# A change to a kernel

A Trainium2 kernel in raw Bass. Each change is traced through the code before it is run; then its result is given, and at the end why.

## The inputs

From the reference program:

~~~python
kernel_name = 'mk_prb_d2_jaxref_r8_d1cbe7'
~~~

The reference program's inputs, by name, type and shape:

~~~text
L0_attn_tokens: float32 [8, 512, 128]
L0_attn_wq: float32 [8, 128, 64]
L0_attn_wk: float32 [8, 128, 64]
L0_attn_wv: float32 [8, 128, 64]
L0_attn_wo: float32 [8, 64, 128]
L0_attn_w_lr: float32 [128, 2]
L0_attn_w_target: float32 [128, 128]
L0_attn_w_gates: float32 [128, 8]
L0_attn_rms_w: float32 [128]
L0_ffn_gate_w: float32 [16, 128]
L0_ffn_gate_bias: float32 [16]
L0_ffn_w1: float32 [16, 64, 128]
L0_ffn_w2: float32 [16, 128, 64]
L0_ffn_w3: float32 [16, 64, 128]
L0_ffn_ws1: float32 [64, 128]
L0_ffn_ws2: float32 [128, 64]
L0_ffn_ws3: float32 [64, 128]
L1_attn_Wq: float32 [128, 128]
L1_attn_Wk: float32 [128, 128]
L1_attn_Wv: float32 [128, 128]
L1_attn_Wo: float32 [128, 128]
L1_ffn_Wqkv: float32 [6, 128, 3072]
L1_ffn_q_scale: float32 [6, 64]
L1_ffn_k_scale: float32 [6, 64]
L1_ffn_Wo: float32 [6, 1024, 128]
L1_ffn_ln_g: float32 [6, 128]
L1_ffn_ln_b: float32 [6, 128]
L1_ffn_W1: float32 [6, 128, 682]
L1_ffn_b1: float32 [6, 682]
L1_ffn_W2: float32 [6, 341, 128]
L1_ffn_b2: float32 [6, 128]
~~~

## The kernel

This version passes the check below. Parts that the changes do not touch are left out, as marked.

~~~python
from contextlib import ExitStack
import numpy as np
import concourse.bass as bass
from concourse import mybir
F32 = mybir.dt.float32
BF16 = mybir.dt.bfloat16
ALU = mybir.AluOpType
ACT = mybir.ActivationFunctionType
AX = mybir.AxisListType
P = 128
D = 128
B, N = 8, 512
T = N // P
NEG = -1.0e30
BANKS, BANK = 8, 512
H0, E0 = 8, 64
PAIRS0 = H0 * E0 // P
EXPERTS, INTER, GROUPS, TOPK, TOPG = 16, 64, 4, 4, 2
CH0 = EXPERTS * INTER // P
H1, E1 = 16, 8
HG = 4
DEPTH, HL, EL, WIN = 6, 16, 64, 32
INNER = HL * EL
PAIRSL = INNER // P
DI = int(D * 4 * 2 / 3)
CW = [114, 114, 113]
QK_SCALE = 8.0
LN_EXP = "natural_log_exp_and_others"
TINY = 2.0 ** 24
LN_TINY_HALF = 12.0 * float(np.log(2.0))
class Steps:
    def __init__(self, sem, keys, past=()):
        self.sem, self.keys, self.past = sem, list(keys), set(past)
        self.at = {k: n + 1 for n, k in enumerate(self.keys)}
        self.n = len(self.keys)
        assert len(self.at) == self.n
        self.sent = 0
    def prime(self, eng):
        if self.n:
            eng.sem_inc(self.sem, self.n)
    def value(self, it, key):
        return (it + 1) * self.n + self.at[key]
    def before(self, it, key):
        return it * self.n + self.at[key]
    def wait(self, eng, it, key):
        if key not in self.past:
            eng.wait_ge(self.sem, self.value(it, key))
    def wait_before(self, eng, it, key):
        if key not in self.past:
            eng.wait_ge(self.sem, self.before(it, key))
    def done(self, ins, key):
        assert self.keys[self.sent % self.n] == key, (key, self.keys[self.sent % self.n])
        self.sent += 1
        ins.then_inc(self.sem, 1)
def settle(eng, passed):
    eng.sem_inc(passed, 1)
class Ring:
    def __init__(self, filled, slots, banks=BANKS):
        self.steps = Steps(filled, [key for key, _ in slots])
        self.banks = banks
        self.index = {key: n for n, (key, _) in enumerate(slots)}
        self.readers = [r for _, r in slots]
    def bank(self, key):
        return self.index[key] % self.banks
    def take(self, pe, it, key):
        n = self.index[key]
        if n >= self.banks:
            for steps, k in self.readers[n - self.banks]:
                steps.wait(pe, it, k)
        else:
            last = max(m for m in range(len(self.readers)) if m % self.banks == n % self.banks)
            for steps, k in self.readers[last]:
                steps.wait_before(pe, it, k)
        return self.bank(key)
    def full(self, eng, it, key):
        self.steps.wait(eng, it, key)
        return self.bank(key)
class Chain:
    def __init__(self, eng, sem, n):
        self.eng, self.sem, self.n, self.sent = eng, sem, n, 0
    def link(self, it, ins):
        ins.then_inc(self.sem, 1)
        self.sent += 1
        self.eng.wait_ge(self.sem, it * self.n + self.sent)
    def end(self):
        assert self.sent == self.n, self.sent
        self.sent = 0
def units_of(heads):
    return [(h, i) for h in range(heads) for i in range(T)]
TURN_LAG, PV_LAG = 4, 6
PROBS, PROBTS = 6, 3
SUMS = 8
# ... lines 93 to 101 left out
SCORE_HEADS = [(0, 3), (3, 6), (6, 9), (9, 12), (12, 14), (14, 16)]
def project(t):
    return [("qk", t, j) for j in range(4)] + [("v", t, j) for j in range(2)]
def turn(t):
    return [("t", t, j) for j in range(4)]
def score(t):
    return [("s", t, g) for g in range(len(SCORE_HEADS))]
def turn_probs(t):
    return [("pt", t, k) for k in range(4)] + ([("pp", t)] if t else [])
def output(t):
    return [("o", t, n) for n in range(2)]
def hidden_chunks():
    return [(a, c) for c in range(3) for a in ("gate", "up")]
BODY = (project(0) + turn_probs(3) + project(1) + output(3) + turn(0) + [("y",)] + score(0)
        + project(2) + turn(1) + [("xt",)] + turn_probs(0) + score(1) + output(0)
        + project(3) + turn(2) + [("xn",)] + turn_probs(1) + score(2) + output(1) + hidden_chunks()
        + turn(3) + turn_probs(2) + score(3) + output(2) + [("y2",)])
TAIL = turn_probs(3) + output(3) + [("y",), ("xt",), ("xn",)] + hidden_chunks() + [("y2",)]
TRIPS = DEPTH * B
class Shared:
    def __init__(self, nc, ctx):
        def sb(name, shape, dt=F32):
            return ctx.enter_context(nc.sbuf_tensor(name, shape, dt))
        self.ident = sb("ident", [P, P])
        self.identb = sb("identb", [P, P], BF16)
        self.maskc = sb("maskc", [P, P], BF16)
        self.maskw = sb("maskw", [P, WIN + P], BF16)
        self.eps5 = sb("eps5", [P, 1])
        self.epst = sb("epst", [P, 1])
        self.lnt = sb("lnt", [P, 1])
        self.state = sb("state", [P, B + 1, N + 1])
        self.psum = [ctx.enter_context(nc.psum_tensor(f"psum{b}", [P, BANK], F32)) for b in range(BANKS)]
def pass0(nc, io, sh, ctx):
    ident, identb, maskc, state, psum = sh.ident, sh.identb, sh.maskc, sh.state, sh.psum
    eps5, epst = sh.eps5, sh.epst
    def sb(name, shape, dt=F32):
        return ctx.enter_context(nc.sbuf_tensor(name, shape, dt))
    def sem(name):
        return ctx.enter_context(nc.semaphore(name))
    def steps(name, keys):
        return Steps(sem(name), keys)
    GR = H0 + EXPERTS
# ... lines 144 to 155 left out
    x, xn, tn = (sb(n, [P, T, D]) for n in ("x", "xn", "tn"))
# ... lines 157 to 186 left out
    maxed = steps("maxed", units)
    turned_v = steps("turned_v", [u for u in units if u[1] % 2 == 0])
    inverted = steps("inverted", units)
    moved = steps("moved", ["tT", "sig", "comb", "x1", "sum"])
    gated = steps("gated", range(CH0 + 1))
    rooted = steps("rooted", ["rstd", "rrms", "rstd1"])
# ... lines 193 to 196 left out
    exped = steps("exped", units)
    turned_s = steps("turned_s", [u for u in units if u[1] % 2 == 1])
# ... lines 199 to 220 left out
    ring = Ring(sem("filled"), slots, BANKS - 2)
# ... lines 222 to 224 left out
    def chunk(c):
        return P if c < CH0 else INTER
# ... lines 227 to 229 left out
    ALL_LOADED = 16 * (len(loads) + 7)
    ALL_MADE = 9
    with nc.Block() as block:
        @block.sync
        def _(sp):
            for dst, name in loads:
                sp.dma_start(dst[tuple(slice(None) for _ in dst.shape)], io[name]).then_inc(const_loaded, 16)
            sp.dma_start(wgr[:, 0:H0], io["wgates"]).then_inc(const_loaded, 16)
            sp.dma_start(wgr[:, H0:GR], io["wroute"]).then_inc(const_loaded, 16)
            sp.dma_start(gbias[:, :], io["gbias"].partition_broadcast(P)).then_inc(const_loaded, 16)
            sp.dma_start(tie16[:, :, :], io["tie16"].partition_broadcast(P)).then_inc(const_loaded, 16)
            sp.dma_start(tie4[:, :, :], io["tie4"].partition_broadcast(P)).then_inc(const_loaded, 16)
            sp.dma_start(w2[:, 0:CH0, :], io["w2"]).then_inc(const_loaded, 16)
            sp.dma_start(w2[0:INTER, CH0, :], io["ws2"]).then_inc(const_loaded, 16)
            sp.sem_inc(stored, 16)
            with sp.Fori(0, B) as it:
                moved.wait_before(sp, it, "x1")
                settle(sp, passed)
                sp.dma_start(x[:, :, :], io["x"][bass.ds(it, 1)].rearrange("s (t p) d -> p (s t) d", p=P)
                             ).then_inc(x_loaded, 16)
                moved.wait(sp, it, "sum")
                settle(sp, passed)
                sp.dma_start(io["sums"][bass.ds(it, 1)].rearrange("s (t p) d -> p (s t) d", p=P), sumout[:, :, :]
                             ).then_inc(stored, 16)
            sp.wait_ge(stored, 16 * B + 16)
        @block.gpsimd
        def _(pool):
            for dst, value in ((eps5[:, :], 1e-5), (epst[:, :], float(np.finfo(np.float32).eps)),
                               (sh.lnt[:, :], LN_TINY_HALF), (qz[:, :, :], 0.0),
                               (v1z[:, :, :, :], 0.0), (state[:, :, :], 0.0)):
                nc.gpsimd.memset(dst, value).then_inc(const_made, 1)
            pool.wait_ge(const_loaded, ALL_LOADED)
            nc.gpsimd.tensor_copy(identb[:, :], ident[:, :]).then_inc(const_made, 1)
            nc.gpsimd.tensor_copy(maskc[:, :], maskc_f[:, :]).then_inc(const_made, 1)
            nc.gpsimd.tensor_copy(sh.maskw[:, :], maskw_f[:, :]).then_inc(const_made, 1)
            scaled.prime(pool)
            def causal(it, tag, heads):
                for n, (h, i) in enumerate(units_of(heads)):
                    p = prob[:, n % PROBS, 0:(i + 1) * P]
                    inverted.wait(pool, it, (tag, n))
                    settle(pool, passed)
                    r = rsum[:, n % SUMS:n % SUMS + 1]
                    if tag == "a":
                        ins = nc.gpsimd.tensor_scalar(p, p, r, sig[:, i, h:h + 1], ALU.mult, ALU.mult)
                    else:
                        ins = nc.gpsimd.tensor_scalar(p, p, r, None, ALU.mult)
                    scaled.done(ins, (tag, n))
            with pool.Fori(0, B) as it:
                moved.wait(pool, it, "sig")
                causal(it, "a", H0)
                causal(it, "b", H1)
# ... lines 281 to 286 left out
            def take(it, key):
                return psum[ring.take(pe, it, key)]
            def turn4(it, key, src):
                ps = take(it, key)
                for t in range(T):
                    last = nc.tensor.transpose(ps[:, t * P:(t + 1) * P], src(t), ident[:, :])
                ring.steps.done(last, key)
            def product(it, key, lhsT, rhs, m=P):
                ps = take(it, key)
                ring.steps.done(nc.tensor.matmul(ps[0:m, :], lhsT, rhs, start=True, stop=True), key)
# ... lines 297 to 406 left out
            def full(it, key):
                return psum[ring.full(act, it, key)]
            def rsqrt(it, key, out, tmp, src, scale, eps):
                chain.link(it, nc.scalar.activation(tmp, src, ACT.Ln, bias=eps[:, 0:1], scale=scale))
                rooted.done(nc.scalar.activation(out, tmp, ACT.Exp, scale=-0.5), key)
            def copy(it, key, dst, src=None, scale=1.0):
                ps = full(it, key)
                copied.done(nc.scalar.activation(dst, ps[:, :] if src is None else src(ps), ACT.Copy, scale=scale),
                            key if key not in names else names[key])
            names = {"xt": "xnT", "x1t": "x1T"}
            def spread_head(it, h):
                spread.done(nc.scalar.activation(qz1[:, h % HG, :], qT1[:, :], ACT.Copy, scale=headmask[:, h:h + 1]), h)
# ... lines 419 to 483 left out
        def _(dve):
# ... lines 485 to 489 left out
            V = nc.vector
            def full(it, key):
                return psum[ring.full(dve, it, key)]
# ... lines 493 to 521 left out
            def gates(it):
                copied.wait(dve, it, "gr")
                chain.link(it, V.tensor_scalar(sig[:, :, :], egr[:, :, :], 1.0, None, ALU.add))
                moved.done(V.reciprocal(sig[:, :, :], sig[:, :, :]), "sig")
# ... lines 526 to 601 left out
                moved.done(V.tensor_tensor(sumout[:, :, :], ps[:, :].rearrange("p (t d) -> p t d", t=T), x1[:, :, :],
                                           ALU.add), "sum")
                chain.end()
def pass1(nc, io, sh, ctx):
    buf = Buffers(nc, ctx)
    transformer(nc, io, sh, buf, ctx, BODY)
    transformer(nc, io, sh, buf, ctx, TAIL)
WK = WIN + P
class Buffers:
    def __init__(self, nc, ctx):
        def sb(name, shape, dt=F32):
            return ctx.enter_context(nc.sbuf_tensor(name, shape, dt))
        self.wqkv, self.wol = sb("wqkv", [P, 3 * INNER]), sb("wol", [P, PAIRSL, D])
        self.w1l, self.w2l = sb("w1l", [P, 2 * DI]), sb("w2l", [P, 3, D])
        self.b1l = sb("b1l", [P, 2, 3])
        self.lng, self.lnb, self.b2l = sb("lng", [P, 1]), sb("lnb", [P, 1]), sb("b2l", [P, 1])
        self.qks = sb("qks", [P, 2, EL])
        self.rot = sb("rot", [P, 4, T, EL])
        self.rots = sb("rots", [P, 4, T, EL])
        self.xw = sb("xw", [P, N + 1])
        self.xm = sb("xm", [P, N + 1])
        self.sq = sb("sq", [P, 2, BANK])
        self.ss, self.ssc = sb("ss", [P, 2 * HL]), sb("ssc", [P, 2, 2 * HL])
        self.lns, self.rn = sb("lns", [P, 2 * HL]), sb("rn", [P, 2, 2 * HL])
        self.cosd, self.sind = sb("cosd", [P, 2, 4, BANK]), sb("sind", [P, 2, 4, BANK])
        self.qk = sb("qk", [P, 4, BANK])
        self.qzl = sb("qzl", [P, 2, HL, P])
        self.kTl = sb("kTl", [P, PAIRSL, N])
        self.vl = sb("vl", [P, T, INNER])
        self.negmaxl = sb("negmaxl", [P, 2, HL])
        self.probl = sb("probl", [P, 2, HL, WK])
        self.pT = sb("pT", [P, HL, P])
        self.pP = sb("pP", [P, HL, WIN])
        self.suml, self.rs = sb("suml", [P, 2, HL]), sb("rs", [P, 2, HL])
        self.oTl = sb("oTl", [P, PAIRSL, N])
        self.stats, self.mv = sb("statsl", [P, T, 6]), sb("mvl", [P, T, 2])
        self.lnv, self.rstd = sb("lnvl", [P, T]), sb("rstdl", [P, T])
        self.x2, self.x2T = sb("x2", [P, T, D]), sb("x2T", [P, N])
        self.gel, self.hf = sb("gel", [P, 2, N]), sb("hf", [P, 3, N])
        self.qkv_loaded, self.o_loaded, self.ffn_loaded, self.rot_loaded, self.made = (
            ctx.enter_context(nc.semaphore(n)) for n in ("qkv_loaded", "o_loaded", "ffn_loaded", "rot_loaded", "made"))
def transformer(nc, io, sh, buf, ctx, order):
    last_part = order is TAIL
    ident, identb, maskw, state, psum = sh.ident, sh.identb, sh.maskw, sh.state, sh.psum
    wqkv, wol, w1l, w2l, b1l, lng, lnb, b2l = buf.wqkv, buf.wol, buf.w1l, buf.w2l, buf.b1l, buf.lng, buf.lnb, buf.b2l
    qks, rot, rots, xw, xm, sq, ss, ssc = buf.qks, buf.rot, buf.rots, buf.xw, buf.xm, buf.sq, buf.ss, buf.ssc
    lns, rn, cosd, sind, qk, qzl, kTl, vl = buf.lns, buf.rn, buf.cosd, buf.sind, buf.qk, buf.qzl, buf.kTl, buf.vl
    negmaxl, probl, pT, pP, suml, rs, oTl, stats = buf.negmaxl, buf.probl, buf.pT, buf.pP, buf.suml, buf.rs, buf.oTl, buf.stats
    mv, lnv, rstd, x2, x2T, gel, hf, qkv_loaded = buf.mv, buf.lnv, buf.rstd, buf.x2, buf.x2T, buf.gel, buf.hf, buf.qkv_loaded
    o_loaded, ffn_loaded, rot_loaded, made = buf.o_loaded, buf.ffn_loaded, buf.rot_loaded, buf.made
    def sem(name):
        return ctx.enter_context(nc.semaphore(name + ("_tail" if last_part else "")))
    def steps(name, keys, rest=lambda key: False):
        if not last_part:
            return Steps(sem(name), keys)
        return Steps(sem(name), [k for k in keys if rest(k)], [k for k in keys if not rest(k)])
    every, of_last = (lambda key: True), (lambda key: key[0] == T - 1)
    pieces = [(t, j) for t in range(T) for j in range(4)]
    groups = [(t, g) for t in range(T) for g in range(len(SCORE_HEADS))]
    fetched = steps("fetched", ["xw"])
    scaled = sem("scaled")
    summed_rot = steps("summed_rot", pieces)
    rotated = steps("rotated", pieces)
    weighed = steps("weighed", groups)
    parts = steps("parts", pieces)
    summed = steps("summed", pieces)
    clamped = steps("clamped", range(T))
    maxed = steps("maxedl", groups)
    weigh_order = [T - 1, *range(T - 1)]
    turned_v = steps("turned_vl", [(t, k) for t in weigh_order for k in (0, 2)], of_last)
    inverted = steps("invertedl", groups)
    mid = steps("mid", ["xm"], every)
    ffn = steps("ffn", ["var", "x2", "x2T"], every)
    hidden = steps("hidden", range(3), every)
    left = steps("left", ["state"], every)
    squared = steps("squared", pieces)
    vcopied = steps("vcopied", [(t, j) for t in range(T) for j in range(2)])
    rooted = steps("rootedl", [0, 1, 2, "ffn", 3], lambda key: key == "ffn")
    tcopied = steps("tcopied", pieces)
    exped = steps("expedl", groups)
    turned_s = steps("turned_sl", [(t, k) for t in weigh_order for k in ([1, 3] + (["pp"] if t else []))], of_last)
    ocopied = steps("ocopied", [(t, j) for t in weigh_order for j in range(2)], of_last)
    gelued = steps("gelued", range(3), every)
    link, rlink, passed = sem("linkl"), sem("rlinkl"), sem("passedl")
    def readers(key):
        kind, at = key[0], key[1:]
        if kind == "qk":
            return [(squared, at)]
        if kind == "v":
            return [(vcopied, at)]
        if kind == "t":
            return [(tcopied, at)]
        if kind == "s":
            return [(exped, at)]
        if kind == "pt":
            return [(turned_s if at[1] % 2 else turned_v, at)]
        if kind == "pp":
            return [(turned_s, (at[0], "pp"))]
        if kind == "o":
            return [(ocopied, at)]
        if kind == "y":
            return [(mid, "xm")]
        if kind == "xt":
            return [(ffn, "x2")]
        if kind == "xn":
            return [(ffn, "x2T")]
        if kind == "gate":
            return [(gelued, at[0])]
        if kind == "up":
            return [(hidden, at[0])]
        return [(left, "state")]
    ring = Ring(sem("filledl"), [(key, readers(key)) for key in order])
    def wait_scored(steps, eng, it, t, key):
        if t == T - 1:
            steps.wait_before(eng, it, key)
        else:
            steps.wait(eng, it, key)
    rest_at = lambda l, s: bass.ds((s + B - 1) % B + 1 - (l * B + s + TRIPS - 1) // TRIPS, 1)
    rest_loads = lambda l, s: (l * B + s + B - 1) // B + 1
    def keys0(t):
        return (t * P - WIN, 0) if t else (0, WIN)
    with nc.Block() as block:
        @block.sync
        def _(sp):
            def load_output(layer):
                sp.dma_start(wol[:, :, :], io["wol"][layer].rearrange("l (c p) d -> p (l c) d", p=P)).then_inc(o_loaded, 16)
            def load_ffn(layer):
                sp.dma_start(w1l[:, :], io["w1l"][layer].rearrange("l p n -> p (l n)")).then_inc(ffn_loaded, 16)
                for dst, name in ((lng, "lng"), (lnb, "lnb"), (b2l, "b2l")):
                    sp.dma_start(dst[:, :], io[name][layer].rearrange("l p -> p l")).then_inc(ffn_loaded, 16)
                at = 0
                for c, m in enumerate(CW):
                    sp.dma_start(w2l[0:m, c, :], io["w2l"][layer][:, at:at + m, :].rearrange("l p d -> p (l d)")
                                 ).then_inc(ffn_loaded, 16)
                    for a in range(2):
                        sp.dma_start(b1l[0:m, a, c:c + 1], io["b1l"][layer][:, a * DI + at:a * DI + at + m]
                                     .rearrange("l p -> p l")).then_inc(ffn_loaded, 16)
                    at += m
            if last_part:
                return
            sp.dma_start(rot[:, :, :, :], io["rot"]).then_inc(rot_loaded, 16)
            load_output(slice(0, 1))
            load_ffn(slice(0, 1))
            with sp.Fori(0, DEPTH) as l:
                it = l * B
                one = bass.ds(l, 1)
                ring.steps.wait_before(sp, it, ("v", T - 1, 1))
                settle(sp, passed)
                sp.dma_start(wqkv[:, :], io["wqkv"][one].rearrange("l p n -> p (l n)")).then_inc(qkv_loaded, 16)
                sp.wait_ge(scaled, l * 4 + 4)
                settle(sp, passed)
                sp.dma_start(qks[:, 0, :], io["qs"][one].to_broadcast([P, EL])).then_inc(qkv_loaded, 16)
                sp.dma_start(qks[:, 1, :], io["ks"][one].to_broadcast([P, EL])).then_inc(qkv_loaded, 16)
                ring.steps.wait(sp, it, ("y",))
                settle(sp, passed)
                load_output(one)
                left.wait(sp, it, "state")
                settle(sp, passed)
                load_ffn(one)
        FFN_LOADS = 4 + 3 * 3
        @block.gpsimd
        def _(pool):
            if last_part:
                return
            for s in (summed_rot, rotated, weighed):
                s.prime(pool)
            pool.sem_inc(scaled, 4)
            nc.gpsimd.memset(qzl[:, :, :, :], 0.0).then_inc(made, 1)
            for dst in (xm[:, :], probl[:, 1, :, :], vl[:, T - 2:T, :], oTl[:, :, :]):
                nc.gpsimd.memset(dst, 0.0).then_inc(made, 1)
            nc.gpsimd.tensor_copy(xw[:, :], state[:, 0, :]).then_inc(fetched.sem, 1)
            pool.wait_ge(rot_loaded, 16)
            def work(it, s, key):
                kind, at = key[0], key[1:]
                if kind == "qk":
                    t, j = at
                    parts.wait(pool, it, at)
                    summed_rot.done(nc.gpsimd.tensor_tensor(cosd[:, t % 2, j, :], cosd[:, t % 2, j, :],
                                                            sind[:, t % 2, j, :], ALU.add), at)
                elif kind == "v" and at[1] == 1:
                    t = at[0]
                    rooted.wait(pool, it, t)
                    for j in range(4):
                        if t:
                            ring.steps.wait(pool, it, ("t", t - 1, j))
                        else:
                            ring.steps.wait_before(pool, it, ("t", T - 1, j))
                        summed_rot.wait(pool, it, (t, j))
                        rotated.done(nc.gpsimd.tensor_tensor(
                            qk[:, j, :].rearrange("p (h c) -> p h c", c=EL),
                            cosd[:, t % 2, j, :].rearrange("p (h c) -> p h c", c=EL),
                            rn[:, t % 2, 8 * j:8 * j + 8].unsqueeze(2).to_broadcast([P, 8, EL]), ALU.mult), (t, j))
                    if t == T - 1:
                        left.wait_before(pool, it, "state")
                        ring.steps.wait(pool, it, key)
                        settle(pool, passed)
                        fetched.done(nc.gpsimd.tensor_copy(
                            xw[:, :], state[:, bass.ds((s + 1) % B, 1), :].rearrange("p s n -> p (s n)")), "xw")
                elif kind == "s":
                    t, g = at
                    a, b = SCORE_HEADS[g]
                    _, c0 = keys0(t)
                    inverted.wait(pool, it, at)
                    p = probl[:, t % 2, a:b, c0:WK]
                    weighed.done(nc.gpsimd.tensor_tensor(
                        p, p, rs[:, t % 2, a:b].unsqueeze(2).to_broadcast([P, b - a, WK - c0]), ALU.mult), at)
            with pool.Fori(0, DEPTH) as l:
                pool.wait_ge(qkv_loaded, l * 48 + 48)
                parts.wait_before(pool, l * B, pieces[-1])
                for a in range(2):
                    scale = qks[:, a, :].rearrange("p (two c) -> p two c", two=2)
                    for b, own in ((2 * a, scale), (2 * a + 1, scale[:, ::-1, :])):
                        nc.gpsimd.tensor_tensor(
                            rots[:, b, :, :].rearrange("p t (two c) -> p t two c", two=2),
                            rot[:, b, :, :].rearrange("p t (two c) -> p t two c", two=2),
                            own.unsqueeze(1).to_broadcast([P, T, 2, EL // 2]), ALU.mult).then_inc(scaled, 1)
                with pool.Fori(0, B) as s:
                    it = l * B + s
                    for key in order:
                        work(it, s, key)
        @block.tensor
        def _(pe):
            ring.steps.prime(pe)
            pe.wait_ge(made, 5)
            def fill(it, l, s, key):
                ps = psum[ring.take(pe, it, key)]
                kind, at = key[0], key[1:]
                t = at[0] if at else 0
                if kind in ("qk", "v"):
                    col = (4 if kind == "v" else 0) * BANK + at[1] * BANK
                    last = nc.tensor.matmul(ps[:, :], xw[:, t * P:(t + 1) * P], wqkv[:, col:col + BANK],
                                            start=True, stop=True)
                elif kind == "t":
                    rotated.wait(pe, it, at)
                    for c in range(4):
                        last = nc.tensor.transpose(ps[:, c * P:(c + 1) * P], qk[:, at[1], c * P:(c + 1) * P], ident[:, :])
                elif kind == "s":
                    if at[1] == 0:
                        tcopied.wait(pe, it, (t, 3))
                    heads = range(*SCORE_HEADS[at[1]])
                    k0, c0 = keys0(t)
# ... lines 843 to 845 left out
                                     start=True, stop=False, skip_group_check=True)
                    for n, h in enumerate(heads):
                        last = nc.tensor.matmul(blocks[:, n, c0:WK], qzl[:, t % 2, h, :],
                                                kTl[:, h // 2, k0:(t + 1) * P],
                                                start=False, stop=(n == len(heads) - 1), skip_group_check=True)
                elif kind == "pt":
                    wait_scored(weighed, pe, it, t, (t, next(g for g, (a, b) in enumerate(SCORE_HEADS) if b >= 4 * at[1] + 4)))
                    for c in range(4):
                        last = nc.tensor.transpose(ps[:, c * P:(c + 1) * P], probl[:, t % 2, 4 * at[1] + c, WIN:WK], ident[:, :])
                elif kind == "pp":
                    settle(pe, passed)
                    for h in range(HL):
                        last = nc.tensor.transpose(ps[0:WIN, h * WIN:(h + 1) * WIN], probl[0:WIN, t % 2, h, 0:WIN],
                                                   ident[0:WIN, 0:WIN])
                elif kind == "o":
                    if at[1] == 0:
                        turned_v.wait(pe, it, (t, 2))
                        turned_s.wait(pe, it, (t, "pp" if t else 3))
                        wait_scored(vcopied, pe, it, t, (t, 1))
                    for n, h in enumerate(range(8 * at[1], 8 * at[1] + 8)):
                        half, col = slice(64 * (h % 2), 64 * (h % 2) + 64), n // 2 * P
                        last = nc.tensor.matmul(ps[half, col:col + P], vl[:, t, h * EL:(h + 1) * EL], pT[:, h, :],
                                                start=(n < 2), stop=(t == 0), skip_group_check=True)
                    for n, h in enumerate(range(8 * at[1], 8 * at[1] + 8) if t else ()):
                        half, col = slice(64 * (h % 2), 64 * (h % 2) + 64), n // 2 * P
# ... lines 871 to 873 left out
                elif kind == "y":
                    pe.wait_ge(o_loaded, rest_loads(l, s) * 16)
                    ocopied.wait(pe, it, (T - 1, 1))
                    for c in range(PAIRSL):
                        last = nc.tensor.matmul(ps[:, :], wol[:, c, :], oTl[:, c, :],
                                                start=(c == 0), stop=(c == PAIRSL - 1))
                elif kind == "xt":
                    pe.wait_ge(ffn_loaded, rest_loads(l, s) * (16 * FFN_LOADS))
                    mid.wait(pe, it, "xm")
                    for c in range(T):
                        last = nc.tensor.transpose(ps[:, c * P:(c + 1) * P], xm[:, c * P:(c + 1) * P], ident[:, :])
                elif kind == "xn":
                    ffn.wait(pe, it, "x2")
                    for c in range(T):
                        last = nc.tensor.transpose(ps[:, c * P:(c + 1) * P], x2[:, c, :], ident[:, :])
                elif kind in ("gate", "up"):
                    if key == ("gate", 0):
                        ffn.wait(pe, it, "x2T")
                    col = (DI if kind == "gate" else 0) + sum(CW[:t])
                    last = nc.tensor.matmul(ps[0:CW[t], :], w1l[:, col:col + CW[t]], x2T[:, :], start=True, stop=True)
                else:
                    hidden.wait(pe, it, 2)
                    for c, m in enumerate(CW):
                        last = nc.tensor.matmul(ps[:, :], w2l[0:m, c, :], hf[0:m, c, :], start=(c == 0), stop=(c == 2))
# ... lines 898 to 902 left out
            with pe.Fori(0, DEPTH) as l:
                with pe.Fori(0, B) as s:
                    it = l * B + s
                    pe.wait_ge(qkv_loaded, l * 48 + 48)
                    fetched.wait_before(pe, it, "xw")
                    for key in order:
                        fill(it, l, s, key)
        @block.scalar
        def _(act):
            for s in (squared, vcopied, rooted, tcopied, exped, turned_s, ocopied, gelued):
                s.prime(act)
            act.wait_ge(made, 5)
            chain = Chain(act, rlink, 1 if last_part else T + 1)
            nc.scalar.preload_act_table_set(LN_EXP)
            def read(it, l, s, key):
                kind, at = key[0], key[1:]
                t = at[0] if at else 0
                if kind in ("up", "y2", "y", "xn") or (kind == "pt" and at[1] % 2 == 0):
                    return
                ps = psum[ring.full(act, it, key)]
                if kind == "qk":
                    parts.wait(act, it, at)
                    n = 4 * t + at[1]
                    if n >= 2:
                        summed.wait(act, it, pieces[n - 2])
                    else:
                        summed.wait_before(act, it, pieces[n - 2])
                    squared.done(nc.scalar.activation(sq[:, n % 2, :], ps[:, :], ACT.Square), at)
                elif kind == "v":
                    vcopied.done(nc.scalar.copy(vl[:, t, BANK * at[1]:BANK * (at[1] + 1)], ps[:, :]), at)
                    if at[1] == 1:
                        clamped.wait(act, it, t)
                        chain.link(it, nc.scalar.activation(lns[:, :], ssc[:, t % 2, :], ACT.Ln))
                        rooted.done(nc.scalar.activation(rn[:, t % 2, :], lns[:, :], ACT.Exp, scale=-0.5,
                                                         bias=sh.lnt[:, 0:1]), t)
                elif kind == "t":
                    src = ps[:, :].rearrange("p (c n) -> p c n", n=P)
                    if at[1] < 2:
                        dst = qzl[:, t % 2, 8 * at[1]:8 * at[1] + 8, :].rearrange("p (c two) n -> p c two n", two=2)
                        nc.scalar.copy(dst[0:EL, :, 0, :], src[0:EL, :, :])
                        last = nc.scalar.copy(dst[EL:P, :, 1, :], src[EL:P, :, :])
                    else:
                        last = nc.scalar.copy(kTl[:, 4 * at[1] - 8:4 * at[1] - 4, t * P:(t + 1) * P], src)
                    tcopied.done(last, at)
                elif kind == "s":
                    maxed.wait(act, it, at)
                    _, c0 = keys0(t)
                    for n, h in enumerate(range(*SCORE_HEADS[at[1]])):
                        last = nc.scalar.activation(probl[:, t % 2, h, c0:WK], ps[:, n * WK + c0:(n + 1) * WK], ACT.Exp,
                                                    bias=negmaxl[:, t % 2, h:h + 1], accum_out=suml[:, t % 2, h:h + 1])
                    exped.done(last, at)
                elif kind == "pt":
                    turned_s.done(nc.scalar.copy(pT[:, 4 * at[1]:4 * at[1] + 4, :], ps[:, :].rearrange("p (h n) -> p h n", n=P)), at)
                elif kind == "pp":
                    turned_s.done(nc.scalar.copy(pP[P - WIN:P, :, :], ps[0:WIN, :].rearrange("p (h n) -> p h n", n=WIN)), (t, "pp"))
                elif kind == "o":
                    ocopied.done(nc.scalar.copy(oTl[:, 4 * at[1]:4 * at[1] + 4, t * P:(t + 1) * P],
                                                ps[:, :].rearrange("p (c n) -> p c n", n=P)), at)
                elif kind == "xt":
                    ffn.wait(act, it, "var")
                    chain.link(it, nc.scalar.activation(lnv[:, :], mv[:, :, 1], ACT.Ln, bias=sh.eps5[:, 0:1]))
                    rooted.done(nc.scalar.activation(rstd[:, :], lnv[:, :], ACT.Exp, scale=-0.5), "ffn")
                elif kind == "gate":
                    if t == 0:
                        act.wait_ge(ffn_loaded, rest_loads(l, s) * (16 * FFN_LOADS))
                    if t == 2:
                        hidden.wait(act, it, 0)
                    m = CW[t]
                    gelued.done(nc.scalar.activation(gel[0:m, t % 2, :], ps[0:m, :], ACT.Gelu, bias=b1l[0:m, 1, t:t + 1]), t)
                    if t == 2:
                        nc.scalar.preload_act_table_set(LN_EXP)
# ... lines 974 to 982 left out
                        read(it, l, s, key)
                    chain.end()
        @block.vector
        def _(dve):
            for s in (parts, summed, clamped, maxed, turned_v, inverted, mid, ffn, hidden, left):
                s.prime(dve)
            dve.wait_ge(made, 5)
            V = nc.vector
            chain = Chain(dve, link, LINKS1)
            HALF = D // 2
            def unshift(ins_of, it_rows=((0, HALF, 0), (HALF, D, 1))):
                for a, b, d in it_rows:
                    last = ins_of(a, b, d)
                return last
            def sum_squares(it, piece):
                squared.wait(dve, it, piece)
                j = piece[1]
                summed.done(V.tensor_reduce(ss[:, 8 * j:8 * j + 8], sq[:, j % 2, :].rearrange("p (h c) -> p h c", c=EL),
                                            AX.X, ALU.add), piece)
            def invert(it, t, g):
                a, b = SCORE_HEADS[g]
                exped.wait(dve, it, (t, g))
                inverted.done(V.reciprocal(rs[:, t % 2, a:b], suml[:, t % 2, a:b]), (t, g))
            def read(it, l, s, key):
                kind, at = key[0], key[1:]
                t = at[0] if at else 0
                if kind == "v" and at[1] == 0:
                    sum_squares(it, (t, 3))
                    summed.wait(dve, it, (t, 3))
                    clamped.done(V.tensor_scalar(ssc[:, t % 2, :], ss[:, :], 1e-24, TINY, ALU.max, ALU.mult), t)
                if kind in ("v", "t", "pp", "o", "gate") or (kind == "pt" and at[1] % 2):
                    return
                ps = psum[ring.full(dve, it, key)]
                if kind == "qk":
                    j = at[1]
                    if t >= 2:
                        rotated.wait(dve, it, (t - 2, j))
                    else:
                        rotated.wait_before(dve, it, (t + 2, j))
                    table = 2 * (j // 2)
                    heads = ps[:, :].rearrange("p (h two c) -> p h two c", two=2, c=EL // 2)
# ... lines 1024 to 1033 left out
                    a, b = SCORE_HEADS[at[1]]
                    nh = b - a
                    blocks = ps[:, 0:nh * WK].rearrange("p (h k) -> p h k", k=WK)
                    maxed.done(V.tensor_reduce(negmaxl[:, t % 2, a:b], blocks[:, :, c0:WK], AX.X, ALU.max, negate=True), at)
                    if at[1]:
                        invert(it, t, at[1] - 1)
                elif kind == "pt":
                    turned_v.done(V.tensor_copy(pT[:, 4 * at[1]:4 * at[1] + 4, :], ps[:, :].rearrange("p (h n) -> p h n", n=P)), at)
                elif kind == "y":
                    mid.done(unshift(lambda a, b, d: V.tensor_tensor(
                        xm[a:b, d:N + d], ps[a:b, :], state[a:b, rest_at(l, s), d:N + d].rearrange("p s n -> p (s n)"),
                        ALU.add)), "xm")
                elif kind == "xt":
# ... lines 1047 to 1052 left out
                    ffn.done(last, "var")
                    ffn.wait(dve, it, "var")
                    rooted.wait(dve, it, "ffn")
                    for c in range(T):
                        last = V.tensor_scalar(x2[:, c, :], ps[:, c * P:(c + 1) * P], mv[:, c, 0:1], rstd[:, c:c + 1],
# ... lines 1058 to 1061 left out
                    ffn.done(V.tensor_scalar(x2T[:, :], ps[:, :], lng[:, 0:1], lnb[:, 0:1], ALU.mult, ALU.add), "x2T")
                elif kind == "up":
                    m = CW[t]
                    gelued.wait(dve, it, t)
                    hidden.done(V.scalar_tensor_tensor(out=hf[0:m, t, :], in0=ps[0:m, :], scalar=b1l[0:m, 0, t:t + 1],
                                                       in1=gel[0:m, t % 2, :], op0=ALU.add, op1=ALU.mult), t)
# ... lines 1068 to 1077 left out
            with dve.Fori(0, DEPTH) as l:
                with dve.Fori(0, B) as s:
                    it = l * B + s
                    dve.wait_ge(scaled, l * 4 + 8)
                    for key in order:
                        read(it, l, s, key)
                        if key[0] == "s" and key[2] == len(SCORE_HEADS) - 1:
                            invert(it, *key[1:])
                    chain.end()
def pass2(nc, io, sh, ctx):
    ident, state, psum = sh.ident, sh.state, sh.psum
    def sb(name, shape, dt=F32):
        return ctx.enter_context(nc.sbuf_tensor(name, shape, dt))
    def sem(name):
        return ctx.enter_context(nc.semaphore(name))
    xf, sums, out = sb("xf", [P, N]), sb("sums_in", [P, T, D]), sb("outs", [P, T, D])
    straight, turned, added, loaded, stored, passed = (sem(n) for n in ("straight", "turned", "added", "loaded",
                                                                         "stored2", "passed2"))
    tokens = "s (t p) d -> p (s t) d"
    with nc.Block() as block:
        @block.sync
        def _(sp):
            sp.sem_inc(stored, 16)
            with sp.Fori(0, B) as s:
                sp.wait_ge(added, s + 1)
                settle(sp, passed)
                sp.dma_start(sums[:, :, :], io["sums"][bass.ds(s, 1)].rearrange(tokens, p=P)).then_inc(loaded, 16)
                sp.wait_ge(added, s + 2)
                settle(sp, passed)
                sp.dma_start(io["out"][bass.ds(s, 1)].rearrange(tokens, p=P), out[:, :, :]).then_inc(stored, 16)
            sp.wait_ge(stored, 16 * B + 16)
        @block.scalar
        def _(act):
            with act.Fori(0, B) as s:
                act.wait_ge(turned, s + 1)
                one = bass.ds(s, 1)
                nc.scalar.copy(xf[0:D // 2, :], state[0:D // 2, one, 0:N].rearrange("p s n -> p (s n)"))
                nc.scalar.copy(xf[D // 2:D, :], state[D // 2:D, one, 1:N + 1].rearrange("p s n -> p (s n)")
                               ).then_inc(straight, 1)
        @block.tensor
        def _(pe):
            pe.sem_inc(turned, 1)
            with pe.Fori(0, B) as s:
                pe.wait_ge(straight, s + 1)
                pe.wait_ge(added, s + 1)
                for t in range(T):
                    last = nc.tensor.transpose(psum[0][:, t * P:(t + 1) * P], xf[:, t * P:(t + 1) * P], ident[:, :])
                last.then_inc(turned, 1)
        @block.vector
        def _(dve):
            dve.sem_inc(added, 1)
            with dve.Fori(0, B) as s:
                dve.wait_ge(turned, s + 2)
                dve.wait_ge(loaded, s * 16 + 16)
                dve.wait_ge(stored, s * 16 + 16)
                nc.vector.tensor_tensor(out[:, :, :], psum[0][:, :].rearrange("p (t d) -> p t d", t=T), sums[:, :, :],
                                        ALU.add).then_inc(added, 1)
# ... lines 1135 to 1138 left out
        sh = Shared(nc, ctx)
# ... lines 1140 to 1160 left out
def masks():
    q, k = np.arange(P)[:, None], np.arange(P)[None, :]
    causal = np.where(k <= q, 0.0, NEG)
    r = np.arange(WIN + P)[None, :] - WIN
    window = np.where((r <= q) & (q <= r + WIN), 0.0, NEG)
    return causal.astype(np.float32), window.astype(np.float32)
def kernel(**inputs):
# ... lines 1168 to 1177 left out
    up = lambda w, shared: np.concatenate([w.reshape(EXPERTS * INTER, D), shared], 0).T
# ... lines 1179 to 1196 left out
    io = {k[3:]: nc.dram_tensor(k, v.shape, mybir.dt.from_np(v.dtype), kind="ExternalInput").ap()
          for k, v in arrays.items()}
    io["out"] = nc.dram_tensor("out", (B, N, D), F32, kind="ExternalOutput").ap()
    io["sums"] = nc.dram_tensor("sums", (B, N, D), F32, kind="Internal").ap()
# ... lines 1201 to 1204 left out
~~~

## The check

Each version is built for the chip and then run in the instruction-level simulator with its race detector on. The run must end, and the outputs must be finite and agree with the reference within bounds. A version can fail by a data race, a semaphore race, a deadlock, NaN or inf, wrong values, a read of memory that it has not written, or a refusal by the build. The simulator fills memory that was never written with NaN and refuses most reads of bytes that still belong to an earlier tile.

## Change 1, to the kernel above

~~~diff
--- before.py
+++ after.py
@@ -112,11 +112,15 @@
     return [("o", t, n) for n in range(2)]
 def hidden_chunks():
     return [(a, c) for c in range(3) for a in ("gate", "up")]
-BODY = (project(0) + turn_probs(3) + project(1) + output(3) + turn(0) + [("y",)] + score(0)
-        + project(2) + turn(1) + [("xt",)] + turn_probs(0) + score(1) + output(0)
-        + project(3) + turn(2) + [("xn",)] + turn_probs(1) + score(2) + output(1) + hidden_chunks()
-        + turn(3) + turn_probs(2) + score(3) + output(2) + [("y2",)])
-TAIL = turn_probs(3) + output(3) + [("y",), ("xt",), ("xn",)] + hidden_chunks() + [("y2",)]
+def mix(a, b):
+    at = [((n + 0.5) / len(x), key) for x in (a, b) for n, key in enumerate(x)]
+    return [key for _, key in sorted(at, key=lambda p: p[0])]
+BODY = (turn(3) + mix(project(0), turn_probs(2)) + mix(score(3), output(2))
+        + turn(0) + mix(project(1), turn_probs(3)) + mix(score(0), output(3)) + [("y",)]
+        + turn(1) + mix(project(2), [("xt",)] + turn_probs(0)) + mix(score(1), output(0) + [("xn",)])
+        + turn(2) + mix(project(3), turn_probs(1)) + mix(score(2), output(1) + hidden_chunks()) + [("y2",)])
+OF_LAST = (turn(3) + turn_probs(2) + score(3) + output(2) + turn_probs(3) + output(3)
+           + [("y",), ("xt",), ("xn",)] + hidden_chunks() + [("y2",)])
 TRIPS = DEPTH * B
 class Shared:
     def __init__(self, nc, ctx):
@@ -605,7 +609,7 @@
 def pass1(nc, io, sh, ctx):
     buf = Buffers(nc, ctx)
     transformer(nc, io, sh, buf, ctx, BODY)
-    transformer(nc, io, sh, buf, ctx, TAIL)
+    transformer(nc, io, sh, buf, ctx, OF_LAST)
 WK = WIN + P
 class Buffers:
     def __init__(self, nc, ctx):
@@ -641,7 +645,7 @@
         self.qkv_loaded, self.o_loaded, self.ffn_loaded, self.rot_loaded, self.made = (
             ctx.enter_context(nc.semaphore(n)) for n in ("qkv_loaded", "o_loaded", "ffn_loaded", "rot_loaded", "made"))
 def transformer(nc, io, sh, buf, ctx, order):
-    last_part = order is TAIL
+    last_part = order is OF_LAST
     ident, identb, maskw, state, psum = sh.ident, sh.identb, sh.maskw, sh.state, sh.psum
     wqkv, wol, w1l, w2l, b1l, lng, lnb, b2l = buf.wqkv, buf.wol, buf.w1l, buf.w2l, buf.b1l, buf.lng, buf.lnb, buf.b2l
     qks, rot, rots, xw, xm, sq, ss, ssc = buf.qks, buf.rot, buf.rots, buf.xw, buf.xm, buf.sq, buf.ss, buf.ssc
@@ -651,37 +655,39 @@
     o_loaded, ffn_loaded, rot_loaded, made = buf.o_loaded, buf.ffn_loaded, buf.rot_loaded, buf.made
     def sem(name):
         return ctx.enter_context(nc.semaphore(name + ("_tail" if last_part else "")))
-    def steps(name, keys, rest=lambda key: False):
-        if not last_part:
-            return Steps(sem(name), keys)
-        return Steps(sem(name), [k for k in keys if rest(k)], [k for k in keys if not rest(k)])
-    every, of_last = (lambda key: True), (lambda key: key[0] == T - 1)
+    def steps(name, step_of):
+        found = lambda keys: [x for x in map(step_of, keys) if x is not None]
+        keys = found(order)
+        return Steps(sem(name), keys, set(found(BODY)) - set(keys))
+    def place(*kinds, only=lambda where: True):
+        return lambda key: key[1:] if key[0] in kinds and only(key[1:]) else None
+    def last_of(kind, step):
+        return lambda key: step if key[0] == kind else None
     pieces = [(t, j) for t in range(T) for j in range(4)]
-    groups = [(t, g) for t in range(T) for g in range(len(SCORE_HEADS))]
-    fetched = steps("fetched", ["xw"])
+    fetched = steps("fetched", lambda key: "xw" if key == ("v", T - 1, 1) else None)
     scaled = sem("scaled")
-    summed_rot = steps("summed_rot", pieces)
-    rotated = steps("rotated", pieces)
-    weighed = steps("weighed", groups)
-    parts = steps("parts", pieces)
-    summed = steps("summed", pieces)
-    clamped = steps("clamped", range(T))
-    maxed = steps("maxedl", groups)
-    weigh_order = [T - 1, *range(T - 1)]
-    turned_v = steps("turned_vl", [(t, k) for t in weigh_order for k in (0, 2)], of_last)
-    inverted = steps("invertedl", groups)
-    mid = steps("mid", ["xm"], every)
-    ffn = steps("ffn", ["var", "x2", "x2T"], every)
-    hidden = steps("hidden", range(3), every)
-    left = steps("left", ["state"], every)
-    squared = steps("squared", pieces)
-    vcopied = steps("vcopied", [(t, j) for t in range(T) for j in range(2)])
-    rooted = steps("rootedl", [0, 1, 2, "ffn", 3], lambda key: key == "ffn")
-    tcopied = steps("tcopied", pieces)
-    exped = steps("expedl", groups)
-    turned_s = steps("turned_sl", [(t, k) for t in weigh_order for k in ([1, 3] + (["pp"] if t else []))], of_last)
-    ocopied = steps("ocopied", [(t, j) for t in weigh_order for j in range(2)], of_last)
-    gelued = steps("gelued", range(3), every)
+    summed_rot = steps("summed_rot", place("qk"))
+    rotated = Steps(sem("rotated"), [] if last_part else pieces, pieces if last_part else ())
+    weighed = steps("weighed", place("s"))
+    parts = steps("parts", place("qk"))
+    summed = steps("summed", place("qk"))
+    clamped = steps("clamped", lambda key: key[1] if key[0] == "v" and key[2] == 0 else None)
+    maxed = steps("maxedl", place("s"))
+    turned_v = steps("turned_vl", place("pt", only=lambda where: where[1] % 2 == 0))
+    inverted = steps("invertedl", place("s"))
+    mid = steps("mid", last_of("y", "xm"))
+    ffn = Steps(sem("ffn"), ["var", "x2", "x2T"])
+    hidden = steps("hidden", lambda key: key[1] if key[0] == "up" else None)
+    left = steps("left", last_of("y2", "state"))
+    squared = steps("squared", place("qk"))
+    vcopied = steps("vcopied", place("v"))
+    rooted = steps("rootedl", lambda key: "ffn" if key[0] == "xt" else key[1] if key[0] == "v" and key[2] == 1 else None)
+    tcopied = steps("tcopied", place("t"))
+    exped = steps("expedl", place("s"))
+    turned_s = steps("turned_sl", lambda key: (key[1], "pp") if key[0] == "pp" else
+                     key[1:] if key[0] == "pt" and key[2] % 2 else None)
+    ocopied = steps("ocopied", place("o"))
+    gelued = steps("gelued", lambda key: key[1] if key[0] == "gate" else None)
     link, rlink, passed = sem("linkl"), sem("rlinkl"), sem("passedl")
     def readers(key):
         kind, at = key[0], key[1:]
@@ -711,11 +717,8 @@
             return [(hidden, at[0])]
         return [(left, "state")]
     ring = Ring(sem("filledl"), [(key, readers(key)) for key in order])
-    def wait_scored(steps, eng, it, t, key):
-        if t == T - 1:
-            steps.wait_before(eng, it, key)
-        else:
-            steps.wait(eng, it, key)
+    def wait_made(steps, eng, it, key, before):
+        (steps.wait_before if before else steps.wait)(eng, it, key)
     rest_at = lambda l, s: bass.ds((s + B - 1) % B + 1 - (l * B + s + TRIPS - 1) // TRIPS, 1)
     rest_loads = lambda l, s: (l * B + s + B - 1) // B + 1
     def keys0(t):
@@ -761,16 +764,9 @@
         FFN_LOADS = 4 + 3 * 3
         @block.gpsimd
         def _(pool):
-            if last_part:
-                return
             for s in (summed_rot, rotated, weighed):
                 s.prime(pool)
             pool.sem_inc(scaled, 4)
-            nc.gpsimd.memset(qzl[:, :, :, :], 0.0).then_inc(made, 1)
-            for dst in (xm[:, :], probl[:, 1, :, :], vl[:, T - 2:T, :], oTl[:, :, :]):
-                nc.gpsimd.memset(dst, 0.0).then_inc(made, 1)
-            nc.gpsimd.tensor_copy(xw[:, :], state[:, 0, :]).then_inc(fetched.sem, 1)
-            pool.wait_ge(rot_loaded, 16)
             def work(it, s, key):
                 kind, at = key[0], key[1:]
                 if kind == "qk":
@@ -782,10 +778,7 @@
                     t = at[0]
                     rooted.wait(pool, it, t)
                     for j in range(4):
-                        if t:
-                            ring.steps.wait(pool, it, ("t", t - 1, j))
-                        else:
-                            ring.steps.wait_before(pool, it, ("t", T - 1, j))
+                        ring.steps.wait(pool, it, ("t", (t - 1) % T, j))
                         summed_rot.wait(pool, it, (t, j))
                         rotated.done(nc.gpsimd.tensor_tensor(
                             qk[:, j, :].rearrange("p (h c) -> p h c", c=EL),
@@ -805,6 +798,14 @@
                     p = probl[:, t % 2, a:b, c0:WK]
                     weighed.done(nc.gpsimd.tensor_tensor(
                         p, p, rs[:, t % 2, a:b].unsqueeze(2).to_broadcast([P, b - a, WK - c0]), ALU.mult), at)
+            if last_part:
+                for key in order:
+                    work(0, 0, key)
+                return
+            for dst in (qzl[:, :, :, :], xm[:, :], qk[:, :, :], kTl[:, :, :], probl[:, :, :, :], vl[:, :, :], oTl[:, :, :]):
+                nc.gpsimd.memset(dst, 0.0).then_inc(made, 1)
+            nc.gpsimd.tensor_copy(xw[:, :], state[:, 0, :]).then_inc(fetched.sem, 1)
+            pool.wait_ge(rot_loaded, 16)
             with pool.Fori(0, DEPTH) as l:
                 pool.wait_ge(qkv_loaded, l * 48 + 48)
                 parts.wait_before(pool, l * B, pieces[-1])
@@ -822,7 +823,7 @@
         @block.tensor
         def _(pe):
             ring.steps.prime(pe)
-            pe.wait_ge(made, 5)
+            pe.wait_ge(made, 7)
             def fill(it, l, s, key):
                 ps = psum[ring.take(pe, it, key)]
                 kind, at = key[0], key[1:]
@@ -832,7 +833,7 @@
                     last = nc.tensor.matmul(ps[:, :], xw[:, t * P:(t + 1) * P], wqkv[:, col:col + BANK],
                                             start=True, stop=True)
                 elif kind == "t":
-                    rotated.wait(pe, it, at)
+                    wait_made(rotated, pe, it, at, t == T - 1)
                     for c in range(4):
                         last = nc.tensor.transpose(ps[:, c * P:(c + 1) * P], qk[:, at[1], c * P:(c + 1) * P], ident[:, :])
                 elif kind == "s":
@@ -849,7 +850,7 @@
                                                 kTl[:, h // 2, k0:(t + 1) * P],
                                                 start=False, stop=(n == len(heads) - 1), skip_group_check=True)
                 elif kind == "pt":
-                    wait_scored(weighed, pe, it, t, (t, next(g for g, (a, b) in enumerate(SCORE_HEADS) if b >= 4 * at[1] + 4)))
+                    wait_made(weighed, pe, it, (t, next(g for g, (a, b) in enumerate(SCORE_HEADS) if b >= 4 * at[1] + 4)), t == 2)
                     for c in range(4):
                         last = nc.tensor.transpose(ps[:, c * P:(c + 1) * P], probl[:, t % 2, 4 * at[1] + c, WIN:WK], ident[:, :])
                 elif kind == "pp":
@@ -861,7 +862,7 @@
                     if at[1] == 0:
                         turned_v.wait(pe, it, (t, 2))
                         turned_s.wait(pe, it, (t, "pp" if t else 3))
-                        wait_scored(vcopied, pe, it, t, (t, 1))
+                        wait_made(vcopied, pe, it, (t, 1), t >= 2)
                     for n, h in enumerate(range(8 * at[1], 8 * at[1] + 8)):
                         half, col = slice(64 * (h % 2), 64 * (h % 2) + 64), n // 2 * P
                         last = nc.tensor.matmul(ps[half, col:col + P], vl[:, t, h * EL:(h + 1) * EL], pT[:, h, :],
@@ -911,7 +912,7 @@
         def _(act):
             for s in (squared, vcopied, rooted, tcopied, exped, turned_s, ocopied, gelued):
                 s.prime(act)
-            act.wait_ge(made, 5)
+            act.wait_ge(made, 7)
             chain = Chain(act, rlink, 1 if last_part else T + 1)
             nc.scalar.preload_act_table_set(LN_EXP)
             def read(it, l, s, key):
@@ -986,7 +987,7 @@
         def _(dve):
             for s in (parts, summed, clamped, maxed, turned_v, inverted, mid, ffn, hidden, left):
                 s.prime(dve)
-            dve.wait_ge(made, 5)
+            dve.wait_ge(made, 7)
             V = nc.vector
             chain = Chain(dve, link, LINKS1)
             HALF = D // 2
~~~

### Trace

1. The diff, hunk by hunk.
 - `BODY`, `OF_LAST`: `mix` interleaves lists. `turn(3)`, `score(3)`, `turn_probs(2)` and `output(2)` move into the following trip and into the last part. They touch all eight PSUM banks through `Ring`.
 - `pass1`, `last_part`: `TAIL` becomes `OF_LAST`.
 - `steps(name, step_of)`: step keys follow `order`, with the remaining `BODY` keys in `past`. `rotated` and `ffn` are built directly.
 - `wait_made`: an explicit before/same-trip flag.
 - Pool: the early return goes, the last part runs `work(0, 0, key)`, there are seven memsets instead of five, and `("t", (t - 1) % T, j)` is waited on in the same trip.
 - PE: `made` 7, and new waits for `t`, `pt` and `o`. ACT and DVE: `made` 7 only.

2. Slots and mixing. `BODY` has 24+16+24+19+8+4+6 = 101 slots, and `OF_LAST` has 4+5+6+2+5+2+3+6+1 = 34. `mix(project(0), turn_probs(2))` gives qk0, pt0, qk1, pt1, qk2, pt2, qk3, pt3, v0, pp, v1. At the wrap, n=0 waits for the reader of slot 96, n=4 for slot 100 (`left`), and n=5 for slot 93. `take` computes this from `self.readers`, so reuse of a bank is guarded.

3. Does `rotated` count correctly? Pool emits (0,0)..(3,3) over projects 0..3, which is the order of `pieces`. At trip 0, PE for `("t",3,0)` waits for 0*16+13, met by the prime of 16, and reads the zeros of the `qk` memset after `made` 7. At trip 1 it waits for 29 = 16+13, the rotation of trip 0. At trip 47 it waits for 47*16+13. Pool's overwrite `rotated(0,j)` waits for fill `("t",3,j)` of the same trip, and that fill is first in `BODY`. This closes.

4. Initial bytes: `qzl, xm, qk, kTl, probl, vl, oTl` are seven memsets, and all three consumers wait for 7. In trip 0 score(3) sees zero keys plus the window mask, hence finite exponentials. `y` of trip 0 uses `rest_at(0,0)` = 7+1-0 = slot 8, the spare slot of `state`. No NaN arises there.

5. `kTl` and `qzl`. score(3) reads columns 352..511: block 2 from the previous trip and block 3 from this trip's `turn(3)`. `turn(2)` rewrites block 2 only later. `qzl[1]` is written by turn(3), read by score(3), and rewritten by turn(1). ACT writes only after the later `t` fill on PE. The Trainium skill's TensorE page says matmuls complete in program order, so that fill's semaphore covers the earlier reads. `tcopied.wait(pe, it, (t, 3))` covers the reverse direction.

6. `probl`, `pT`, `rs`. Half 0 goes: turn_probs(2), score(0), turn_probs(0), score(2). Half 1 goes: score(3), turn_probs(3), score(1), turn_probs(1). For `pt` with t=2 the wait is for the previous trip's `weighed`; all others follow their score in the same trip. k=3 gives group 5, and `pp` always comes after k=3. DVE overwrites `rs[t%2]` only after a score fill that follows this `pt` wait on PE. Each output stands before the next `pt` fill that overwrites `pT`. Ordered.

7. `vl` and `oTl`. output(2) reads blocks 1 and 2 of the previous trip, before projects 1 and 2. output(3) reads 2 and 3, before projects 2 and 3. `wait_made(vcopied, ..., t >= 2)` names the previous trip, and outputs 0 and 1 the current one. `y` waits for `ocopied (3,1)`, which follows (2,1), while blocks 0 and 1 come from the previous trip; output(0) overwrites block 0 only after `y`. Correct.

8. Order of small steps: `xt` stands after qk(2,0), so `rooted` is [0, 1, "ffn", 2, 3], the order in which ACT emits it. ACT links 4+1 = T+1. `gate` and score interleave on ACT. The Trainium skill's ScalarE page says a pass puts a table load before an activation that needs one, so Gelu between Exps costs time. `gel` half 0 is reused at t=2 after `hidden.wait(act, it, 0)`.

9. Can the body block itself? Pool in trip it: qk(0), v(0,1), s(3), qk(1), v(1,1), s(0), and so on. PE's `pt(3,3)` needs `weighed(3,5)`, which pool handles before any qk(1). `inverted(3,5)` comes from the printed line in the dve body loop: `if key[0] == "s" and key[2] == len(SCORE_HEADS) - 1: invert(it, *key[1:])`. `fetched` is sent at v(3,1), before s(2), and PE waits for it only at the top of the next trip. No cycle appears.

10. The last part. Keys absent from it, such as `vcopied`, `rotated` and `weighed (2,g)`, are in `past`, and `wait_before` skips them. `weighed` has six keys: prime 6, then 7..12. Pool: `inverted.wait(pool, 0, (3, g))` needs 6+g+1, that is 7..12. Who increments `inverted_tail`? Inside `read`, `if at[1]: invert(it, t, at[1] - 1)` runs at g=1..5 and yields groups 0..4, so the semaphore reaches 6+5 = 11. Group 5 has no call inside `read`; in the body it comes only from the extra line after `read` in the `Fori` loop.

11. Does the last part have that extra call? Its dve loop lies in left-out lines 1068 to 1077, so this cannot be read directly. Printed facts: before the change `TAIL` held no `s` key, so that loop needed no `invert`; no hunk touches it; the body's call is inline in the `Fori` loop rather than in `read` or a shared helper. On the printed lines nothing sends group 5 in the last part.

12. Consequence: the tail's pool, newly running there, waits for `inverted` >= 12 with the value at 11. `weighed` stays at 6+5 = 11. PE at `("pt", 3, 3)` picks g=5 (`b >= 16`) and waits for 12. `turned_s (3,"pp")`, output(3), `y` and everything after cannot proceed; DVE stops at a fill that never comes. `Steps.done` asserts only the next key, never that a list is complete, so the build does not object. `chain.end()` counts other links.

13. Remaining check: tail pT(2) reads `probl[0]` of the final trip, across the boundary of two `nc.Block`s, as `qk` does. Pool's memsets stand after the tail's return, so they are not repeated over live data.

14. Weighing: the reordered body closes in steps 3 to 9. The exposed place is the last part's missing inverse for group 5 of block 3. If the left-out loop indeed only reads its keys, the stall occurs on every schedule. The forecast is a hang in the second `transformer` block, with the unseen loop as the remaining doubt.

Verdict before the run: it deadlocks (chance of passing: 27 in 100).

### Result

The version deadlocked.

~~~text
DeadlockException: Deadlock detected!
simulate(): machine quiescent with 24 timeline(s) still parked — deadlock:
  core 0 I-7171: parked on SemWait { wait: SyncWait { sync_type: semaphore, id: 165, ant_name: Some("invertedl_tail"), wait_mode: sem_ge_imm, wait_value: Some(12), wait_reg: None }, receive_overhead_ns: 35 }
  core 0 I-7319: parked on SemWait { wait: SyncWait { sync_type: semaphore, id: 159, ant_name: Some("weighed_tail"), wait_mode: sem_ge_imm, wait_value: Some(12), wait_reg: None }, receive_overhead_ns: 29 }
  core 0 I-7480: parked on SemWait { wait: SyncWait { sync_type: semaphore, id: 181, ant_name: Some("filledl_tail"), wait_mode: sem_ge_imm, wait_value: Some(55), wait_reg: None }, receive_overhead_ns: 8 }
[cut]
~~~

## Trying a fix

Steps 10 to 12 found this: `invertedl_tail` 12 is Pool's wait for (3,5), `weighed_tail` 12 is PE's at ("pt",3,3), and `filledl_tail` 55 = 34+21 is that slot's fill. The list is cut. Moving the last group's `invert` into `read` serves both parts.

~~~diff
--- before.py
+++ after.py
@@ -1039,4 +1039,6 @@
                     if at[1]:
                         invert(it, t, at[1] - 1)
+                    if at[1] == len(SCORE_HEADS) - 1:
+                        invert(it, t, at[1])
                 elif kind == "pt":
                     turned_v.done(V.tensor_copy(pT[:, 4 * at[1]:4 * at[1] + 4, :], ps[:, :].rearrange("p (h n) -> p h n", n=P)), at)
@@ -1083,6 +1085,4 @@
                     for key in order:
                         read(it, l, s, key)
-                        if key[0] == "s" and key[2] == len(SCORE_HEADS) - 1:
-                            invert(it, *key[1:])
                     chain.end()
 def pass2(nc, io, sh, ctx):
~~~

Group 5 is now inverted in `read`, after its own `maxed`, so `invertedl_tail` reaches 6+6 = 12 and Pool, PE and ACT go on. The body issues the same instructions in the same order, and its call is removed, so nothing is sent twice. The remaining risk is a race or wrong values that the stall hid, in the newly run end of the last part; the traced counts there close, so a pass is likely. Chance of passing: 80 in 100.

The patched version passed the check.

The run confirms the cause: once group 5 is inverted inside `read`, the last part runs to its end and the outputs agree; the patched version was not run on a chip. The patch cures the fault, since Pool now multiplies by a computed reciprocal in `rs`. In the body it adds no wait; in the last part the new call brings one, the `exped.wait` inside `invert`, which the reciprocal needs because it reads `suml`. It takes back no part of the change. The last part's own vector loop could take the call instead, but it likely lies in left-out lines.

## Why change 1 failed

A wait for a count passes only if the instructions that run send that many increments. In this code each part has its own semaphores for its `Steps` and its `Ring`, so there the part's own instructions must send the count; `made`, `o_loaded` and `ffn_loaded` in `Buffers` serve both parts. `Steps.done` checks the order of the keys, not that the list is complete. Before the change `TAIL` held no `s` key and Pool returned early there, so the last part needed no inverse. A chip would hang too (not run); the Trainium skill's page Debugging Trainium Hangs lists unsatisfiable semaphore waits as a cause.

The trace in hindsight. The forecast was right. Steps 10 and 12 decided it, and both hold. Step 11 rested on the left-out loop of the vector engine and said so; the deadlock bears its reading out. The pass of the patched version, which leaves the new order alone, supports the closings of steps 3 to 9 in the simulator.

To carry over. When a work list shared by a loop and a separate last part gains new kinds of key, count for each semaphore the increments each part really emits, including calls that stand in the loop body outside the shared helper, against the highest value waited for.
